# A change to a kernel

A Trainium2 kernel in raw Bass. Each change is traced through the code before it is run; then its result is given, and at the end why.

## The kernel

This version passes the check below. Parts that the changes do not touch are left out, as marked.

~~~python
import concourse.bass as bass
from concourse import mybir
from contextlib import ExitStack
fp32 = mybir.dt.float32
bf16 = mybir.dt.bfloat16
i32 = mybir.dt.int32
u32 = mybir.dt.uint32
ALU = mybir.AluOpType
ACT = mybir.ActivationFunctionType
AX = mybir.AxisListType
def gps_layer(nc, x, src_col, src_row, edge_attr, u_in, W1, b1, W2, b2, WqkvT, bqkv, WprojT, bproj, temperature,
              routerT, ew1, eb1, ew2, eb2, out):
    N, C = x.shape
    P = 125
    T = N // P
    EA = edge_attr.shape[1]
    ET = src_col.shape[1]
    CH = 16
# ... lines 19 to 21 left out
    TW = 80
    TROWS = 3328
    SR = 16
    OR = 32
# ... lines 26 to 30 left out
    H = temperature.shape[0]
    D = C // H
    E = ew1.shape[0]
    OFF = 16
    QC = OFF * D // 128
    LF = 16 + D + 1
# ... lines 37 to 39 left out
    REG = N + 128
    NS = 2 * N // 128 + E
    BATCHES = ((0, 6), (6, 12), (12, 17), (17, 22), (22, T))
    XF = C + 2
    F = EA + 1
# ... lines 45 to 53 left out
    with ctx:
        def sb(name, shape, dt=fp32):
            return ctx.enter_context(nc.sbuf_tensor(name, shape, dt))
        def sem(name):
            return ctx.enter_context(nc.semaphore(name))
        tables = [nc.dram_tensor(f"edge_sums{k}", (TROWS, TW), fp32, kind="Internal").ap() for k in range(G4)]
        hpre_dram = nc.dram_tensor("hpre_rows", (T * 128, MC * P), fp32, kind="Internal").ap()
        routed = nc.dram_tensor("routed_rows", (E * REG + 128, XF), fp32, kind="Internal").ap()
# ... lines 62 to 70 left out
        edges = sb("edges", [128, 2, CH, F])
        same = sb("same", [128, SR, 128])
        sums = sb("sums", [128, OR, TW])
# ... lines 74 to 103 left out
        pad_rows = sb("pad_rows", [128, XF])
        row_idx = sb("row_idx", [128, 2, T], u32)
        pad_row = sb("pad_row", [1, E], i32)
# ... lines 107 to 149 left out
        ml = carve([2 * LF, H // 2, 2 * VW])
        attnT = carve([128, 2, KC, P])
        ssq = carve([P, 2, H])
        nm = carve([P, 2, H])
        r2 = carve([P, 2, H])
        rr = carve([P, 2, H])
        rq = carve([P, 2, H])
        rq2 = carve([P, 2, H])
        ry = carve([P, 2, H])
        r1_off[0] = 0
        xl_all = carve([128, T, XF])
        hpre2 = carve([128, 2, MC * P])
        after_xl = r1_off[0]
        aggT = carve([EA + 1, T * P])
        cinv = carve([P, T])
        cmax = carve([P, T])
        hs = carve([128, 2, MC * P])
        tokr = carve([128, 2, KC * P])
        st2 = carve([P, 2, 6])
        mv2 = carve([P, 2, 2])
        sd2 = carve([P, 2, 1])
        eps_col = carve([P, 1])
        rs2 = carve([P, 2, 1])
        lg = carve([P, T, E])
        shifted = carve([P, T, E])
        rest = carve([P, T, E])
        pick = carve([P, T, E])
        most = max(t1 - t0 for t0, t1 in BATCHES)
        chosen = carve([P, 2, T, E])
        both = carve([P, E * most])
        upto = carve([P, E * most])
        picked = carve([P, 2, most, E])
        rows_f = carve([P, 2, most])
        keeps = {n_: carve([P, E * n_]) for n_ in sorted({t1 - t0 for t0, t1 in BATCHES})}
# ... lines 184 to 190 stand in the diff
        e_pad = carve([128, E])
        e_end = carve([128, E])
        past = carve([128, NS, E])
        pasts = carve([128, NS, E])
        exp_f = carve([128, NS])
        row_f = carve([128, NS])
        r1_off[0] = after_xl
        xs = carve([128, SB, XF])
        xsT = carve([128, 2, C])
        hT = carve([128, 2, C])
        w1_now = carve([128, 2, KC, C])
        ys = carve([128, SB, C])
        y_idx = carve([128, SB], u32)
        FT = 5
        rank8 = sb("rank8", [P, E])
        NW = E * KC * C
        r2t = sb("r2t", [128, 2 * NW])
        bias_more = r2t[0:NBR, T * C:T * C + C]
        brest = r2t[0:NBR, T * C + C:T * C + 2 * C]
        bparts = r2t[0:NBR, T * C + 2 * C:T * C + 2 * C + 3 * C // 2].bitcast(bf16).rearrange("p (a c) -> p a c", a=3)
        zero_rows = r1[:, 0:TROWS // 128 * TW]
        x_dev = mq[0:P, :, :, :].rearrange("p g c e -> p (g c e)")[:, 0:XC * C].rearrange("p (t c) -> p t c", t=XC)
        phi_m = r2t[:, 0:(H // 2) * QC * 128].rearrange("p (g n) -> p g n", g=H // 2)
        phi = r2t[0:P, 0:2 * H * OFF * D].rearrange("p (u h o d) -> p u h o d", u=2, h=H, o=OFF)
        ew1_s = r2t[:, 0:NW].rearrange("p (k n) -> p k n", k=KC)
        ew2_s = r2t[:, NW:2 * NW].rearrange("p (k n) -> p k n", k=KC)
        ps = ctx.enter_context(nc.psum_tensor("ps", [128, 8 * BANK], fp32))
        def bank(b, parts=128, a=0, z=BANK):
            return ps[0:parts, b * BANK + a:b * BANK + z]
        gate = sem("gate")
        src_loaded = sem("src_loaded")
        x_loaded = [sem(f"x_loaded{c}") for c in range(T // XC)]
        b_loaded = sem("b_loaded")
        wqkv_loaded = sem("wqkv_loaded")
# ... lines 225 to 242 left out
        mean_ready = sem("mean_ready")
# ... lines 244 to 280 left out
        qinv_ready = sem("qinv_ready")
        qroot_ready = sem("qroot_ready")
        qdup_ready = sem("qdup_ready")
        qlin_ready = sem("qlin_ready")
        qphi_ready = [sem(f"qphi_ready{h}") for h in range(2)]
        qlast_ready = sem("qlast_ready")
        NJ = H + 2
        grp_ps = [sem(f"grp_ps{j}") for j in range(2)]
        grp_ready = [sem(f"grp_ready{j}") for j in range(2)]
        y_added = sem("y_added")
        yT_ready = sem("yT_ready")
        y_ps = sem("y_ps")
        attn_ready = sem("attn_ready")
        attnT_ps = sem("attnT_ps")
        attnT_ready = sem("attnT_ready")
        proj_ps = sem("proj_ps")
        x1_ready = sem("x1_ready")
        ew_loaded = sem("ew_loaded")
        hpre_back = [sem(f"hpre_back{h}") for h in range(2)]
        ha_ps = sem("ha_ps")
        hsum_ready = sem("hsum_ready")
        hs_ready = sem("hs_ready")
        gnn_ps = sem("gnn_ps")
        x2_ready = sem("x2_ready")
        var2_ready = sem("var2_ready")
        sd2_ready = sem("sd2_ready")
        xl_ready = sem("xl_ready")
        tok_ps = sem("tok_ps")
        tokr_ready = sem("tokr_ready")
        lg_ps = sem("lg_ps")
        lg_ready = sem("lg_ready")
        sh_ready = sem("sh_ready")
        ex_ready = sem("ex_ready")
        mask_ready = sem("mask_ready")
# ... lines 315 to 330 stand in the diff
        xsT_ready = sem("xsT_ready")
        eh_ps = sem("eh_ps")
        hT_ready = sem("hT_ready")
        w1_copied = sem("w1_copied")
        ey_ps = sem("ey_ps")
        ys_ready = sem("ys_ready")
        idx_ready = sem("idx_ready")
        ys_stored = [sem(f"ys_stored{h}") for h in range(SB)]
        yb_loaded = [sem(f"yb_loaded{g}") for g in range(T // FT)]
        yb_added = sem("yb_added")
        stored = sem("stored")
        block = ctx.enter_context(nc.Block())
        PARTS = ((0, 112), (112, P))
        def wait(eng, s, n):
            if not (isinstance(n, int) and n <= 0):
                eng.wait_ge(s, n)
        def hold(eng, s, n):
            if isinstance(n, int):
                wait(eng, s, n)
            else:
                eng.wait_ge(s, n)
                eng.sem_inc(gate)
        def tiles(body, behind, between=()):
            between = dict(between)
            for t in range(T + behind):
                if t in between:
                    between[t]()
                body(t, t % 2, t // 2)
        def table_sb(k):
            w = (srow[:, 0, :].bitcast(fp32), srow[:, 1, :].bitcast(fp32), same[:, :, :].rearrange("p r c -> p (r c)"),
                 edges[:, :, :, :].rearrange("p h c f -> p (h c f)"))[k]
            return w[0:P, 0:T * TW].rearrange("p (t f) -> p t f", t=T)
        def edge_sum(j):
            return j // CH, j // CH % 2, j % CH
# ... lines 365 to 380 left out
        def outputs_of(g):
            if g < 2:
                at_ = (srow[:, :, :].rearrange("p h c -> p (h c)").bitcast(fp32), sums[:, :, :].rearrange("p r f -> p (r f)"))[g]
# ... lines 384 to 399 left out
        def overlapped(v, u, h0, nh, off):
            w = v[:, u, h0:h0 + nh, off:]
            return bass.AP(w.tensor, w.offset, [w.ap[0], [2 * D, nh], [1, OFF - off], [1, D]])
# ... lines 403 to 405 left out
        def _(sp):
# ... lines 407 to 410 left out
            def load_edges(c):
                wait(sp, dedup_ps, CH // G4 * (c - 1))
                sp.dma_start(edges[:, c % 2, :, 0:EA], edge_attr.rearrange("(p j) f -> p j f", p=128)[:, c * CH:(c + 1) * CH, :]
# ... lines 414 to 439 left out
            load_late(w1x[:, :, :], W1[0:C, :].rearrange("(k p) n -> p k n", p=128))
            load_late(w1a[0:EA, :], W1[C:C + EA, :])
            load_late(w1u[:, :], W1[C + EA:C + EA + 128, :])
            load_late(w1a[EA:EA + 1, :], b1.rearrange("(a n) -> a n", a=1))
            load_late(u0[:, :], u_in[0:1, :].rearrange("a p -> p a"), slow=True)
            for k in range(KC):
                load_late(b1_cols[:, k, :], eb1[:, k * 128:(k + 1) * 128].rearrange("e p -> p e"), slow=True)
            load_late(temp[:, :], temperature.rearrange("(a n) -> a n", a=1).to_broadcast([P, H]))
            load_late(wproj[:, :, :], WprojT.rearrange("(k p) n -> p k n", p=128))
            load_late(w2s[:, :, :], W2.rearrange("(k p) n -> p k n", p=128))
            load_late(wr[:, :, :], routerT.rearrange("(k p) n -> p k n", p=128))
            for c in range(4, NCH):
                load_rows(c)
                load_edges(c)
            sp.wait_ge(same_ready, ET)
            sp.wait_ge(dedup_ps, NGR)
            for k in range(G4):
                sp.wait_ge(added[k], 16 * NGR)
                for a, z in PARTS:
                    sp.dma_start(table_sb(k)[a:z], tables[k][0:N, :].rearrange("(p t) f -> p t f", p=P)[a:z]).then_inc(tables_back[k], 16)
            hv = hpre_dram.rearrange("(t p) c -> t p c", p=128)
            def load_hpre(t, u, k):
                if not inside(t):
                    return
                wait(sp, hsum_ready, t - 1)
                sp.dma_start(hpre2[:, u, :], hv[bass.ds(t, 1), :, :].rearrange("a p c -> (a p) c")).then_inc(hpre_back[u], 16)
            sp.wait_ge(x1_ready, T)
            sp.wait_ge(hpre_stored[0], 16 * (T // 2 + 1))
            sp.wait_ge(hpre_stored[1], 16 * (T // 2))
            load_hpre(0, 0, 0)
            load_hpre(1, 1, 0)
            for k in range(KC):
                for dst, w in ((ew1_s, ew1), (ew2_s, ew2)):
# ... lines 473 to 492 stand in the diff
                    wait(sp, ys_ready, s - (SB - 1))
                    wait(sp, idx_ready, s - (SB - 1))
                    sp.dma_start(xs[:, h, :], routed[bass.ds(row, 128), :]).then_inc(xs_loaded[h], 16)
            steps(sp, load_steps, SB, 0)
            for h in range(SB):
                sp.wait_ge(ys_stored[h], 16 * ((NS - h + SB - 1) // SB))
            sp.wait_ge(ey_ps, NS)
            for g in range(T // FT):
                for a, z in PARTS:
                    sp.dma_start(outputs_of(g)[a:z, 0, :, :], youts[0:N, :]
                                 .rearrange("(p t) c -> p t c", p=P)[a:z, g * FT:(g + 1) * FT, :]).then_inc(yb_loaded[g], 16)
            for g in range(0, T // FT, 2):
                sp.wait_ge(yb_added, g + 1)
                for a, z in PARTS:
                    sp.dma_start(out.rearrange("(p t) c -> p t c", p=P)[a:z, g * FT:(g + 1) * FT, :],
                                 x_res[a:z, g * FT:(g + 1) * FT, :]).then_inc(stored, 16)
            sp.wait_ge(stored, 32 * (T // FT))
        @block.gpsimd
        def _(pool):
            n = [0]
            def iota(v, pattern, cm=0):
                pool.iota(v, pattern, base=0, channel_multiplier=cm,
                          allow_small_or_imprecise_dtypes=True).then_inc(consts, 1)
            pool.memset(edges[:, :, :, EA:F], 1.0).then_inc(edges_one, 1)
            pool.memset(zeros[:, :], 0.0).then_inc(consts, 1)
            pool.iota(spare_row[:, :], [[0, 1]], base=N, channel_multiplier=1,
                      allow_small_or_imprecise_dtypes=True).then_inc(consts, 1)
            pool.memset(below[:, :], 1.0).then_inc(consts, 1)
            pool.memset(ones[:, :], 1.0).then_inc(consts, 1)
            pool.memset(ident[:, :], 0.0).then_inc(consts, 1)
            pool.memset(upper[:, :], -1.0).then_inc(consts, 1)
            pool.iota(rank8[:, :], [[-1, E]], base=E, channel_multiplier=0,
                      allow_small_or_imprecise_dtypes=True).then_inc(consts, 1)
            iota(dst_row[:, :], [[1, T]], T)
            iota(reg_start[:, :], [[REG, E]])
            iota(step_row[:, :], [[128, NS]])
            pool.memset(pad_rows[:, 0:C + 1], 0.0).then_inc(consts, 1)
            pool.memset(bias_more[:, :], 0.0).then_inc(bias_zeroed, 1)
            pool.iota(pad_rows[:, C + 1:XF], [[0, 1]], base=2 * N, channel_multiplier=1,
# ... lines 532 to 541 left out
            pool.affine_select(out=sq_half[:, :], in_=sq_half[:, :], compare_op=ALU.is_ge, fill=0.5, base=-D,
                               pattern=[[0, 1]], channel_multiplier=1).then_inc(consts, 1)
            for lo, w in ((2 * LF - 1, SC2), (LF + 16, 1.0), (LF, SC4), (LF - 1, SC2), (16, 1.0)):
                pool.affine_select(out=mask[:, :], in_=mask[:, :], compare_op=ALU.is_ge, fill=w, base=-lo,
                                   pattern=[[0, 2 * VE]], channel_multiplier=1).then_inc(pool_step, 1)
                n[0] += 1
                pool.wait_ge(pool_step, n[0])
            pool.affine_select(out=mask[:, 0:VE], in_=mask[:, 0:VE], compare_op=ALU.is_ge, fill=0.0, base=LF - 1,
                               pattern=[[0, VE]], channel_multiplier=-1).then_inc(consts, 1)
            pool.affine_select(out=mask[:, VE:2 * VE], in_=mask[:, VE:2 * VE], compare_op=ALU.is_ge, fill=0.0, base=-LF,
                               pattern=[[0, VE]], channel_multiplier=1).then_inc(consts, 1)
            def pool_link(ins):
                n[0] += 1
                ins.then_inc(pool_step, 1)
                pool.wait_ge(pool_step, n[0])
            pool.memset(ones3[:, :], 1.0).then_inc(ones_ready, 1)
            pool.memset(ones3w[:, :], 1.0).then_inc(ones_ready, 1)
            pool_link(pool.memset(vn[:, :, :, :], 0.0))
            pool.memset(vr[:, :, :, :], 0.0).then_inc(mix_init, 1)
            pool.memset(vn[:, :, :, D:VE], 1.0 / N).then_inc(mix_init, 1)
            pool.memset(last[:, :, :, LF - 1:LF], 1.0).then_inc(mix_init, 1)
            pool.sem_inc(mix_init)
            for g in range(NGR):
                if g % (CH // G4) == 0:
                    pool.wait_ge(addr_ready, g // (CH // G4) + 1)
                pool.wait_ge(sums_ready, g + 1)
                for k in range(G4):
                    j = g * G4 + k
                    if g == 0:
                        pool.wait_ge(tables_zeroed[k], 16)
                    wait(pool, added[k], 16 * g)
                    pool.indirect_dma_start(out=tables[k], out_offset=bass.IndirectOffsetOnAxis(ap=addr[:, j:j + 1], axis=0),
                                            in_=sums[:, j % OR, :], in_offset=None, compute_op=ALU.add).then_inc(added[k], 16)
            pool.wait_ge(x1_ready, T)
# ... lines 576 to 595 stand in the diff
            def scatter_outputs(sts):
                for s, h, nth in filter(some, sts):
                    hold(pool, ys_ready, s + 1)
                    hold(pool, idx_ready, s + 1)
                    pool.indirect_dma_start(out=youts, out_offset=bass.IndirectOffsetOnAxis(ap=y_idx[:, h:h + 1], axis=0),
                                            in_=ys[:, h, :], in_offset=None, bounds_check=2 * N - 1, oob_is_err=False).then_inc(ys_stored[h], 16)
            steps(pool, scatter_outputs, SB, 0)
        @block.scalar
        def _(act):
            def load(dst, s, done):
                act.dma_start(dst, s).then_inc(done, 16)
            load(bias_rows[0:3, :], bqkv.rearrange("(a n) -> a n", a=3), b_loaded)
            load(bias_rows[3:4, :], bproj.rearrange("(a n) -> a n", a=1), b_loaded)
            load(bias_rows[4:4 + E, :], eb1, b_loaded)
            load(bias_rows[4 + E:4 + 2 * E, :], eb2, b_loaded)
            act.wait_ge(bias_zeroed, 1)
            load(bias_more[3:4, :], b2.rearrange("(a n) -> a n", a=1), b_loaded)
            xv = x.rearrange("(p t) c -> p t c", p=P)
            for a, z in PARTS:
                load(x_res[a:z, 0:XC, :], xv[a:z, 0:XC, :], x_loaded[0])
            load(wqkv[:, :, :], WqkvT.rearrange("(k p) n -> p k n", p=128), wqkv_loaded)
            def sums_copy(g):
                b, c0 = dedup_at(g)
                act.wait_ge(dedup_ps, g + 1)
                wait(act, added[G4 - 1], 16 * (g - OR // G4 + 2))
                r0 = g % (OR // G4) * G4
                act.activation(sums[:, r0:r0 + G4, 0:F], bank(b, 128, c0, c0 + G4 * F).rearrange("p (k f) -> p k f", k=G4),
                               ACT.Copy).then_inc(sums_ready, 1)
            def x_sums(c):
                act.wait_ge(x_loaded[c], 32)
                for t in range(c * XC, (c + 1) * XC):
                    act.activation(x_dev[:, t % XC, :], x_res[:, t, :], ACT.Copy, accum_out=x_sum[:, t:t + 1]).then_inc(x_stats, 1)
                act.wait_ge(x_stats, c * (2 * XC + 2) + XC)
                here = slice(c * XC, (c + 1) * XC)
                act.activation(neg_mean[:, here], x_sum[:, here], ACT.Copy, scale=-1.0 / C).then_inc(x_stats, 1)
            def x_squares(c):
# ... lines 632 to 637 left out
                act.activation(rstd[:, here], rstd[:, here], ACT.Copy, scale=1.0 / C, bias=LN_EPS).then_inc(x_stats, 1)
# ... lines 639 to 649 left out
            def xT_copy(t, u):
# ... lines 651 to 654 left out
                act.activation(xT[:, u, :, :], bank(0, 128, 0, KC * P).rearrange("p (k c) -> p k c", k=KC),
                               ACT.Copy).then_inc(xT_ready, 1)
            def pass1(t, u, k):
                if inside(t):
# ... lines 659 to 662 left out
                    act.activation(kdup[:, u, :, :].rearrange("p h (a d) -> p h a d", a=2),
                                   bank(1 + u, P, 0, C).rearrange("p (h d) -> p h d", h=H).unsqueeze(2)
                                   .to_broadcast([P, H, 2, D]), ACT.Copy).then_inc(kdup_ready, 1)
                    wait(act, m_added, t - 1)
                    act.activation(vn[:, u, :, 0:D], bank(1 + u, P, C, 2 * C).rearrange("p (h d) -> p h d", h=H),
                                   ACT.Copy, scale=1.0 / N).then_inc(vn_ready, 1)
# ... lines 669 to 671 left out
                    act.activation(xT_all[:, :, bass.ds(t * P, P)], xT[:, u, :, :], ACT.Copy).then_inc(xT_kept, 1)
# ... lines 673 to 696 left out
            def attn_copy(t, u):
# ... lines 698 to 700 left out
                act.activation(attnT[:, u, :, :], bank(7, 128, 0, KC * P).rearrange("p (k c) -> p k c", k=KC),
                               ACT.Copy).then_inc(attnT_ready, 1)
            def pass2(t, u, k):
                if inside(t):
                    for j in range(NJ):
                        rows = 2 * LF if j == H else 128
                        if j < NJ - 1:
                            wait(act, grp_ps[j % 2], split(t, j))
                            wait(act, y_added, t * (H // 2 + 1) + max(j // 2 - 1, 0))
                            act.activation(phT[0:rows, j // 2 % 2 * 2 + j % 2, :], bank(1 + j % 2, rows, 0, QC * P),
                                           ACT.Copy).then_inc(grp_ready[j % 2], 1)
                        else:
                            wait(act, grp_ps[j % 2], split(t, j))
                            wait(act, hpre_stored[u], k * 16)
                            act.activation(hpre[:, u, :], bank(1 + j % 2, 128, 0, MC * P), ACT.Copy).then_inc(grp_ready[j % 2], 1)
                            hold(act, grp_ready[j % 2], split(t, j))
                            act.dma_start(hpre_dram[bass.ds(t * 128, 128), :], hpre[:, u, :]).then_inc(hpre_stored[u], 16)
                        for g in pass2_groups(t)[{5: 0, 7: 1, 8: 2}.get(j, NGR):][:1]:
                            sums_copy(g)
                        if j == 2:
                            q_square(t + 2, u)
                        if j == 4:
                            q_root(t + 2, u)
                        if j == 5:
                            attn_copy(t - 1, 1 - u)
                else:
                    attn_copy(t - 1, 1 - u)
            for t in range(2):
                q_square(t, t)
                q_root(t, t)
            tiles(pass2, 2)
            for b in range(NBK):
                nb = min(BPB, T - b * BPB) * P
                act.wait_ge(aggT_ps, b + 1)
                act.activation(aggT[0:EA, b * BPB * P:b * BPB * P + nb], bank((0, 7, 5, 6)[b % 4], EA, 0, nb),
                               ACT.Copy).then_inc(aggT_ready, 1)
            def relu(t, u):
                if not inside(t):
                    return
                wait(act, hsum_ready, t + 1)
                act.activation(hs[:, u, :], hs[:, u, :], ACT.Relu).then_inc(hs_ready, 1)
            def sd(t, u):
                if not inside(t):
                    return
                wait(act, var2_ready, t + 1)
                act.activation(sd2[:, u, :], mv2[:, u, 1:2], ACT.Sqrt, bias=eps_col[:, 0:1]).then_inc(sd2_ready, 1)
            def tok_copy(t, u):
                if not inside(t):
                    return
                wait(act, tok_ps, t + 1)
                wait(act, lg_ps, t - 1)
# ... lines 752 to 762 stand in the diff
                tok_copy(t - 3, 1 - u)
            def exps(b):
                t0, t1 = BATCHES[b]
                act.wait_ge(sh_ready, 2 * b + 2)
# ... lines 767 to 772 stand in the diff
                s, h, nth = st
                wait(act, xs_ps, s + 1)
                wait(act, eh_ps, s - 1)
                act.activation(xsT[:, h % 2, :], bank(h % 2, 128, 0, C), ACT.Copy).then_inc(xsT_ready, 1)
            def gelu(st):
                if not some(st):
                    return
                s, h, nth = st
                wait(act, eh_ps, s + 1)
                wait(act, ey_ps, s - 1)
                for k in range(KC):
                    z = act.activation(hT[:, h % 2, k * 128:(k + 1) * 128], bank(2 + h % 2, 128, k * 128, (k + 1) * 128), ACT.Gelu,
                                       bias=step_bias[:, k, bass.ds(s, 1)])
                z.then_inc(hT_ready, 1)
            def expert_steps(sts):
                for st in sts:
                    xsT_copy(step_at(st, 2))
                    gelu(step_at(st, 1))
            xsT_copy((0, 0, 0))
            xsT_copy((1, 1, 0))
            act.wait_ge(table_ready, 1)
            gelu((0, 0, 0))
            steps(act, expert_steps, SB, 2)
            for h in range(SB):
                act.wait_ge(ys_stored[h], 16 * ((NS - h + SB - 1) // SB))
            act.wait_ge(ey_ps, NS)
            for g in range(T // FT):
                for a, z in PARTS:
                    act.dma_start(outputs_of(g)[a:z, 1, :, :], youts[N:2 * N, :]
                                 .rearrange("(p t) c -> p t c", p=P)[a:z, g * FT:(g + 1) * FT, :]).then_inc(yb_loaded[g], 16)
            for g in range(1, T // FT, 2):
                act.wait_ge(yb_added, g + 1)
                for a, z in PARTS:
                    act.dma_start(out.rearrange("(p t) c -> p t c", p=P)[a:z, g * FT:(g + 1) * FT, :],
                                 x_res[a:z, g * FT:(g + 1) * FT, :]).then_inc(stored, 16)
        @block.tensor
        def _(pe):
            mm = pe.matmul
            def dedup(g):
# ... lines 812 to 816 left out
                for k in range(G4):
                    j = g * G4 + k
                    m = mm(bank(b, 128, c0 + k * F, c0 + (k + 1) * F), lhsT=same[:, j % SR, :], rhs=edges[:, h, j % CH, :],
# ... lines 820 to 898 left out
            def group(t, u, j):
# ... lines 900 to 914 left out
                else:
                    for c in range(MC):
                        for kk in range(KC):
                            m = mm(bank(1 + j % 2, 128, c * P, (c + 1) * P), lhsT=w1x[:, kk, c * 128:(c + 1) * 128],
                                   rhs=xT_all[:, kk, bass.ds(t * P, P)], start=(kk == 0), stop=(kk == KC - 1))
# ... lines 920 to 1003 left out
            pe.wait_ge(mean_ready, 1)
# ... lines 1005 to 1011 left out
            def ha(t, u):
# ... lines 1013 to 1015 left out
                for m in range(MC):
                    z = mm(bank(1 + u, 128, m * P, (m + 1) * P), lhsT=w1a[:, m * 128:(m + 1) * 128], rhs=aggT[:, bass.ds(t * P, P)],
# ... lines 1018 to 1023 left out
                wait(pe, x2_ready, t - 1)
                for m in range(MC):
                    z = mm(bank(3 + u, P, 0, C), lhsT=hs[:, u, m * P:(m + 1) * P], rhs=w2s[:, m, :], start=(m == 0),
                           stop=(m == MC - 1))
                z.then_inc(gnn_ps, 1)
            def tok_T(t, u):
                if not inside(t):
                    return
                wait(pe, xl_ready, t + 1)
                wait(pe, tokr_ready, t)
                for k in range(KC):
                    m = pe.transpose(bank(5, 128, k * P, (k + 1) * P), xl_all[0:P, t, k * 128:(k + 1) * 128], ident[0:P, 0:P])
                m.then_inc(tok_ps, 1)
            def router(t, u):
                if not inside(t):
                    return
                wait(pe, tokr_ready, t + 1)
                wait(pe, lg_ready, t)
                for k in range(KC):
                    m = mm(bank(6, P, 0, E), lhsT=tokr[:, u, k * P:(k + 1) * P], rhs=wr[:, k, :], start=(k == 0), stop=(k == KC - 1))
                m.then_inc(lg_ps, 1)
            def gnn(t, u, k):
                ha(t, u)
                layer2(t - 1, 1 - u)
                tok_T(t - 3, 1 - u)
                router(t - 4, u)
            def ranks(b):
                t0, t1 = BATCHES[b]
                n_ = t1 - t0
                pe.wait_ge(mask_ready, b + 1)
                here = bank(0, P, 0, n_ * E)
                mm(here, lhsT=upper[:, :], rhs=both[:, 0:E * n_].rearrange("p (e t) -> p t e", e=E), start=True, stop=False)
                mm(here, lhsT=ones[0:P, 0:P], rhs=upto[:, 0:E * n_].rearrange("p (e t) -> p t e", e=E), start=False, stop=False)
                mm(here, lhsT=ones[0:P, 0:P], rhs=carry.unsqueeze(1).to_broadcast([P, n_, E]), start=False, stop=True
# ... lines 1058 to 1064 stand in the diff
            def xs_T(st):
                if not some(st):
                    return
                s, h, nth = st
                wait(pe, xs_loaded[h], nth * 16 + 16)
                wait(pe, xsT_ready, s - 1)
                for k in range(KC):
                    m = pe.transpose(bank(h % 2, 128, k * 128, (k + 1) * 128), xs[:, h, k * 128:(k + 1) * 128], ident[:, :])
                m.then_inc(xs_ps, 1)
            def layer(dst, xt, w, bias_row, col):
                for k in range(KC):
                    mm(dst, lhsT=xt[:, k * 128:(k + 1) * 128], rhs=w[:, k, bass.ds(col, C)], start=(k == 0), stop=False)
                return mm(dst, lhsT=ones3w[:, :], rhs=bias3[:, bias_row:bias_row + E, :].rearrange("p e c -> p (e c)")[:, bass.ds(col, C)],
                          start=False, stop=True)
            def expert_of(st):
                return pe.value_load(exp_i[0:1, bass.ds(st[0], 1)], min_val=0, max_val=(E - 1) * C) if some(st) else None
            def hidden(st):
                if not some(st):
                    return
                s, h, nth = st
                wait(pe, xsT_ready, s + 1)
                hold(pe, hT_ready, s - 1)
                wait(pe, w1_copied, s + 1)
                for m in range(KC):
                    for k in range(KC):
                        z = mm(bank(2 + h % 2, 128, m * 128, (m + 1) * 128), lhsT=w1_now[:, h % 2, k, m * 128:(m + 1) * 128],
                               rhs=xsT[:, h % 2, k * 128:(k + 1) * 128], start=(k == 0), stop=(k == KC - 1))
                z.then_inc(eh_ps, 1)
            def output(st, col):
                if not some(st):
                    return
                s, h, nth = st
                wait(pe, hT_ready, s + 1)
                hold(pe, ys_ready, s - 1)
# ... lines 1099 to 1111 left out
        def _(v):
            n = [0]
            def link(ins):
                n[0] += 1
                ins.then_inc(dve_step, 1)
                v.wait_ge(dve_step, n[0])
            v.memset(zero_rows, 0.0).then_inc(zero_ready, 1)
            v.memset(sums[:, :, F:TW], 0.0).then_inc(sums_zeroed, 1)
# ... lines 1120 to 1124 left out
            def compare(g):
# ... lines 1126 to 1130 left out
                for j in range(g * G4, (g + 1) * G4):
                    v.scalar_tensor_tensor(same[:, j % SR, :], srow[:, h, j % CH * 128:(j % CH + 1) * 128], src_f[:, j:j + 1],
# ... lines 1133 to 1152 left out
            def xn_of(t, u):
# ... lines 1154 to 1157 left out
                v.tensor_scalar(xn[:, u, :], x_res[:, bass.ds(t, 1), :].rearrange("p a c -> p (a c)"),
                                neg_mean[:, bass.ds(t, 1)], rstd[:, bass.ds(t, 1)], ALU.add, ALU.mult).then_inc(xn_ready, 1)
# ... lines 1160 to 1193 left out
            def xr(t, u):
# ... lines 1195 to 1197 left out
                v.tensor_copy(xT[:, u, :, :], xT_all[:, :, bass.ds(t * P, P)]).then_inc(xr_ready, 1)
# ... lines 1199 to 1233 left out
            def x1(t, u):
# ... lines 1235 to 1237 left out
                xv = x_res[:, bass.ds(t, 1), :].rearrange("p a c -> p (a c)")
# ... lines 1239 to 1302 left out
            v.tensor_tensor(acc[:, :, 0:EA], acc[:, :, 0:EA], cinv.unsqueeze(2).to_broadcast([P, T, EA]), ALU.mult).then_inc(mean_ready, 1)
# ... lines 1304 to 1319 left out
            def xl_of(t, u):
# ... lines 1321 to 1323 left out
                if t == 0:
                    v.wait_ge(rows_clear, 1)
                link(v.reciprocal(rs2[:, u, :], sd2[:, u, :]))
                v.tensor_scalar(xl_all[0:P, t, 0:C], x_res[:, t, :], mv2[:, u, 0:1], rs2[:, u, :], ALU.subtract, ALU.mult).then_inc(xl_ready, 1)
            def lg_of(t, u):
# ... lines 1329 to 1331 left out
                v.tensor_copy(lg[:, bass.ds(t, 1), :].rearrange("p a c -> p (a c)"), bank(6, P, 0, E)).then_inc(lg_ready, 1)
            def gnn(t, u, k):
                hsum(t, u, k)
                x2_of(t - 1, 1 - u)
                xl_of(t - 2, u)
                lg_of(t - 4, u)
            def wide(a):
                return a.unsqueeze(2).to_broadcast([P, a.shape[1], E])
            def lead(b):
                t0, t1 = BATCHES[b]
                n_ = t1 - t0
                r_, z_, k_ = red[:, 0:n_], shifted[:, 0:n_, :], pick[:, 0:n_, :]
                v.wait_ge(lg_ready, t1)
                link(v.tensor_reduce(r_, lg[:, t0:t1, :], AX.X, ALU.max))
                link(v.tensor_tensor(z_, lg[:, t0:t1, :], wide(r_), ALU.subtract))
                first_of(z_, k_, r_, chosen[:, 0, t0:t1, :], n_)
            def first_of(z_, k_, r_, out_, n_):
                link(v.scalar_tensor_tensor(k_, z_, 0.0, rank8[:, :].unsqueeze(1).to_broadcast([P, n_, E]),
                                            ALU.is_equal, ALU.mult))
                link(v.tensor_reduce(r_, k_, AX.X, ALU.max))
                link(v.tensor_tensor(out_, k_, wide(r_), ALU.is_equal))
            def follow(b):
                t0, t1 = BATCHES[b]
                n_ = t1 - t0
                r_, z_, w_, k_ = red[:, 0:n_], shifted[:, 0:n_, :], rest[:, 0:n_, :], pick[:, 0:n_, :]
                one, two = chosen[:, 0, t0:t1, :], chosen[:, 1, t0:t1, :]
                link(v.scalar_tensor_tensor(w_, one, -1e30, z_, ALU.mult, ALU.add))
                v.tensor_reduce(runner[:, t0:t1], w_, AX.X, ALU.max).then_inc(sh_ready, 1)
                v.wait_ge(sh_ready, 2 * b + 1)
                link(v.tensor_tensor(w_, w_, wide(runner[:, t0:t1]), ALU.subtract))
                v.sem_inc(sh_ready)
                first_of(w_, k_, r_, two, n_)
                link(v.tensor_tensor(both[:, 0:E * n_].rearrange("p (e t) -> p e t", e=E), one.rearrange("p t e -> p e t"), two.rearrange("p t e -> p e t"), ALU.add))
                v.tensor_tensor_scan(upto[:, 0:E * n_], keeps[n_], both[:, 0:E * n_], 0.0, ALU.mult, ALU.add).then_inc(mask_ready, 1)
            def weights(b):
                t0, t1 = BATCHES[b]
# ... lines 1368 to 1376 stand in the diff
                v.tensor_tensor(twin[:, :, C], runner[:, t0:t1], r_, ALU.mult)
                v.tensor_scalar(twin[:, :, C + 1], dst_row[:, t0:t1], float(N), None, ALU.add)
            def place(b):
                t0, t1 = BATCHES[b]
                n_ = t1 - t0
                pk = picked[:, :, 0:n_, :]
                v.wait_ge(ranks_ps, b + 1)
                link(v.tensor_tensor(pk, bank(0, P, 0, n_ * E).rearrange("p (t e) -> p t e", e=E).unsqueeze(1)
                                     .to_broadcast([P, 2, n_, E]), chosen[:, :, t0:t1, :], ALU.mult))
                link(v.tensor_reduce(rows_f[:, :, 0:n_], pk, AX.X, ALU.add))
                v.tensor_copy(row_idx[0:P, :, t0:t1], rows_f[:, :, 0:n_]).then_inc(meta_ready, 1)
                v.wait_ge(meta_ready, b + 1)
                v.tensor_tensor(carry, carry, upto[:, 0:E * n_].rearrange("p (e t) -> p e t", e=E)[:, :, n_ - 1], ALU.add).then_inc(carried, 1)
                v.wait_ge(carried, b + 1)
            link(v.memset(eps_col, LN_EPS))
            for keep in keeps.values():
# ... lines 1393 to 1400 stand in the diff
            def routing(at):
                for when, part, b in between:
                    if when == at:
                        part(b)
            tiles(gnn, 4, [(at, lambda at=at: routing(at)) for at in range(T + 4)])
            last_b = len(BATCHES) - 1
            lead(last_b)
# ... lines 1408 to 1414 stand in the diff
            link(v.tensor_scalar(e_i, e_n, 127.0, None, ALU.add))
            link(v.tensor_scalar(e_i, e_i, -128, None, ALU.bitwise_and))
            link(v.tensor_copy(e_pad, e_i))
            link(v.tensor_tensor_scan(e_end, ones[:, 0:E], e_pad, 0.0, ALU.mult, ALU.add))
            link(v.tensor_tensor(past, step_row[:, :].unsqueeze(2).to_broadcast([128, NS, E]),
                                 e_end.unsqueeze(1).to_broadcast([128, NS, E]), ALU.is_ge))
            link(v.tensor_reduce(exp_f, past, AX.X, ALU.add))
            link(v.tensor_tensor(pasts, past, e_pad.unsqueeze(1).to_broadcast([128, NS, E]), ALU.mult))
            link(v.tensor_reduce(row_f, pasts, AX.X, ALU.add))
            link(v.tensor_tensor(row_f, step_row[:, :], row_f, ALU.subtract))
            link(v.scalar_tensor_tensor(row_f, exp_f, float(REG), row_f, ALU.mult, ALU.add))
            link(v.tensor_scalar(row_f, row_f, float(E * REG), None, ALU.min))
            link(v.tensor_copy(row_i[:, :], row_f[0:1, :]))
            link(v.tensor_tensor(pasts[:, :, 1:E], past[:, :, 0:E - 1], past[:, :, 1:E], ALU.subtract))
            link(v.tensor_scalar(pasts[:, :, 0:1], past[:, :, 0:1], -1.0, 1.0, ALU.mult, ALU.add))
            for k in range(KC):
                link(v.tensor_tensor(past, pasts, b1_cols[:, k, :].unsqueeze(1).to_broadcast([128, NS, E]), ALU.mult))
                link(v.tensor_reduce(step_bias[:, k, :], past, AX.X, ALU.add))
            link(v.tensor_scalar(exp_f, exp_f, float(E - 1), float(C), ALU.min, ALU.mult))
            v.tensor_copy(exp_i[:, :], exp_f[0:1, :]).then_inc(table_ready, 1)
            def w1_copy(st):
                if not some(st):
                    return
                s, h, nth = st
                col = v.value_load(exp_i[0:1, bass.ds(s, 1)], min_val=0, max_val=(E - 1) * C)
                wait(v, eh_ps, s - 1)
                v.tensor_copy(w1_now[:, h % 2, :, :], ew1_s[:, :, bass.ds(col, C)]).then_inc(w1_copied, 1)
            def output_rows(st):
                if not some(st):
                    return
                s, h, nth = st
                wait(v, xs_loaded[h], nth * 16 + 16)
                wait(v, ys_stored[h], nth * 16)
                v.tensor_copy(y_idx[:, h:h + 1], xs[:, h, C + 1:XF]).then_inc(idx_ready, 1)
# ... lines 1449 to 1499 left out
~~~

## The check

Each version is built for the chip and then run in the instruction-level simulator with its race detector on. The run must end, and the outputs must be finite and agree with the reference within bounds. A version can fail by a data race, a semaphore race, a deadlock, NaN or inf, wrong values, a read of memory that it has not written, or a refusal by the build. The simulator fills memory that was never written with NaN and refuses most reads of bytes that still belong to an earlier tile.

## Change 1, to the kernel above

~~~diff
--- before.py
+++ after.py
@@ -184,7 +184,8 @@
         carry = carve([P, E])
         runner = carve([P, T])
         red = carve([P, T])
-        second_rows = (same[:, :, :].rearrange("p r c -> p (r c)"), edges[:, :, :, :].rearrange("p h c f -> p (h c f)"))
+        second_rows = (same[:, :, :].rearrange("p r c -> p (r c)"), edges[:, :, :, :].rearrange("p h c f -> p (h c f)"),
+                       sums[:, :, :].rearrange("p r f -> p (r f)"))
         second_rows = [w[:, 0:most * XF].rearrange("p (t f) -> p t f", t=most) for w in second_rows]
         e_n = carve([128, E])
         e_i = carve([128, E], i32)
@@ -315,16 +316,13 @@
         ranks_ps = sem("ranks_ps")
         meta_ready = sem("meta_ready")
         rows_clear = sem("rows_clear")
-        idx_clear = sem("idx_clear")
         second_kept = sem("second_kept")
         pads_put = sem("pads_put")
         residual = sem("residual")
         table_ready = sem("table_ready")
-        routed_rows = [sem(f"routed_rows{c}") for c in range(2)]
-        spare_filled = sem("spare_filled")
+        routed_rows = [sem(f"routed_rows{c}") for c in range(1 + len(second_rows))]
         pads_ready = sem("pads_ready")
         totals_ps = sem("totals_ps")
-        carry_ready = sem("carry_ready")
         carried = sem("carried")
         xs_loaded = [sem(f"xs_loaded{h}") for h in range(SB)]
         xs_ps = sem("xs_ps")
@@ -473,20 +471,20 @@
                     sp.dma_start(dst[:, k, :].rearrange("p (e n) -> p e n", e=E),
                                  w.rearrange("e (k p) n -> k p e n", p=128)[k]).then_inc(ew_loaded, 16)
             sp.wait_ge(consts, 19)
-            sp.dma_start(routed[E * REG:E * REG + 128, :], pad_rows[:, :]).then_inc(spare_filled, 16)
+            sp.dma_start(routed[E * REG:E * REG + 128, :], pad_rows[:, :]).then_inc(pads_put, 16)
             for t in (2, 3):
                 load_hpre(t, t % 2, 0)
             for t in range(4, T):
                 load_hpre(t, t % 2, 0)
             sp.wait_ge(pads_ready, 1)
-            for e in range(E):
+            for e in range(0, E, 2):
                 row = sp.value_load(pad_row[0:1, e:e + 1], min_val=0, max_val=E * REG - 128)
                 sp.dma_start(routed[bass.ds(row, 128), :], pad_rows[:, :]).then_inc(pads_put, 16)
             sp.wait_ge(table_ready, 1)
-            for c in range(2):
-                sp.wait_ge(routed_rows[c], 16 * T)
-            sp.wait_ge(spare_filled, 16)
-            sp.wait_ge(pads_put, 16 * E)
+            sp.wait_ge(routed_rows[0], 16 * T)
+            for k in range(len(second_rows)):
+                sp.wait_ge(routed_rows[1 + k], 16 * sum(t1 - t0 for t0, t1 in BATCHES[k::len(second_rows)]))
+            sp.wait_ge(pads_put, 16 * (E + 1))
             def load_steps(sts):
                 for s, h, nth in filter(some, sts):
                     row = sp.value_load(row_i[0:1, bass.ds(s, 1)], min_val=0, max_val=E * REG)
@@ -576,20 +574,20 @@
             pool.memset(aggT[EA:EA + 1, :], 1.0).then_inc(agg_one, 1)
             pool.wait_ge(hpre_stored[0], 16 * (T // 2 + 1))
             pool.wait_ge(hpre_stored[1], 16 * (T // 2))
+            pool.wait_ge(mean_ready, 1)
             pool.memset(xl_all[96:128, :, :], 0.0).then_inc(rows_clear, 1)
-            pool.wait_ge(mean_ready, 1)
-            for b in range(2):
+            for b in range(len(second_rows)):
                 pool.memset(second_rows[b][96:128, :, :], 0.0).then_inc(rows_clear, 1)
             for b, (t0, t1) in enumerate(BATCHES):
                 pool.wait_ge(meta_ready, b + 1)
                 pool.wait_ge(second_kept, t1)
                 for c in range(2):
                     for t in range(t0, t1):
-                        rows = xl_all[:, t, :] if c == 0 else second_rows[b % 2][:, t - t0, :]
+                        rows = xl_all[:, t, :] if c == 0 else second_rows[b % len(second_rows)][:, t - t0, :]
                         pool.indirect_dma_start(out=routed,
                                                 out_offset=bass.IndirectOffsetOnAxis(ap=row_idx[:, c, t:t + 1], axis=0),
                                                 in_=rows, in_offset=None, bounds_check=E * REG + 127,
-                                                oob_is_err=False).then_inc(routed_rows[c], 16)
+                                                oob_is_err=False).then_inc(routed_rows[c * (1 + b % len(second_rows))], 16)
             for g in range(T // FT):
                 xv = x_res[:, g * FT:(g + 1) * FT, :]
                 pool.tensor_tensor(xv, xv, xl_all[0:P, g * FT:(g + 1) * FT, 0:C], ALU.add).then_inc(residual, 1)
@@ -752,11 +750,11 @@
                 act.activation(tokr[:, u, :], bank(5, 128, 0, KC * P), ACT.Copy).then_inc(tokr_ready, 1)
                 b = next(b for b, (t0, t1) in enumerate(BATCHES) if t < t1)
                 if t == 0:
-                    act.wait_ge(rows_clear, 3)
-                if t == BATCHES[b][0] and b >= 2:
-                    act.wait_ge(routed_rows[1], 16 * BATCHES[b - 2][1])
+                    act.wait_ge(rows_clear, 1 + len(second_rows))
+                if t == BATCHES[b][0] and b >= len(second_rows):
+                    act.wait_ge(routed_rows[1 + b % len(second_rows)], 16 * (BATCHES[b - len(second_rows)][1] - BATCHES[b - len(second_rows)][0]))
                 wait(act, xl_ready, t + 1)
-                act.activation(second_rows[b % 2][0:P, t - BATCHES[b][0], 0:C], xl_all[0:P, t, 0:C], ACT.Copy).then_inc(second_kept, 1)
+                act.activation(second_rows[b % len(second_rows)][0:P, t - BATCHES[b][0], 0:C], xl_all[0:P, t, 0:C], ACT.Copy).then_inc(second_kept, 1)
             def gnn(t, u, k):
                 relu(t, u)
                 sd(t - 1, 1 - u)
@@ -767,6 +765,10 @@
                 act.activation(runner[:, t0:t1], runner[:, t0:t1], ACT.Exp).then_inc(ex_ready, 1)
             tiles(gnn, 4, [(t1 + 6, lambda b=b: exps(b)) for b, (t0, t1) in enumerate(BATCHES[:-1])])
             exps(len(BATCHES) - 1)
+            act.wait_ge(pads_ready, 1)
+            for e in range(1, E, 2):
+                row = act.value_load(pad_row[0:1, e:e + 1], min_val=0, max_val=E * REG - 128)
+                act.dma_start(routed[bass.ds(row, 128), :], pad_rows[:, :]).then_inc(pads_put, 16)
             def xsT_copy(st):
                 if not some(st):
                     return
@@ -1058,7 +1060,7 @@
                    ).then_inc(ranks_ps, 1)
             tiles(gnn, 4, [(t1 + 6, lambda b=b: ranks(b)) for b, (t0, t1) in enumerate(BATCHES[:-1])])
             ranks(len(BATCHES) - 1)
-            pe.wait_ge(carry_ready, 1)
+            pe.wait_ge(carried, len(BATCHES))
             mm(bank(7, 128, 0, E), lhsT=ones[0:P, :], rhs=carry, start=True, stop=True).then_inc(totals_ps, 1)
             pe.wait_ge(table_ready, 1)
             pe.wait_ge(ew_loaded, 16 * 2 * KC)
@@ -1368,9 +1370,9 @@
                 r_ = red[:, 0:t1 - t0]
                 v.wait_ge(ex_ready, b + 1)
                 link(v.tensor_scalar(r_, runner[:, t0:t1], 1.0, 1e-12, ALU.add, ALU.max))
-                if b >= 2:
-                    v.wait_ge(routed_rows[1], 16 * BATCHES[b - 2][1])
-                twin = second_rows[b % 2][0:P, 0:t1 - t0, :]
+                if b >= len(second_rows):
+                    v.wait_ge(routed_rows[1 + b % len(second_rows)], 16 * (BATCHES[b - len(second_rows)][1] - BATCHES[b - len(second_rows)][0]))
+                twin = second_rows[b % len(second_rows)][0:P, 0:t1 - t0, :]
                 link(v.reciprocal(r_, r_))
                 v.tensor_copy(xl_all[0:P, t0:t1, C], r_)
                 v.tensor_copy(xl_all[0:P, t0:t1, C + 1], dst_row[:, t0:t1])
@@ -1393,8 +1395,7 @@
                 link(v.memset(keep, 1.0))
                 link(v.memset(keep.rearrange("p (e t) -> p e t", e=E)[:, :, 0:1], 0.0))
             link(v.tensor_scalar(carry, reg_start[0:P, :], ident[0:P, 0:1], None, ALU.mult))
-            v.memset(row_idx[:, :, :], 1 << 20).then_inc(idx_clear, 1)
-            v.wait_ge(idx_clear, 1)
+            link(v.memset(row_idx[:, :, :], 1 << 20))
             between = []
             for b, (t0, t1) in enumerate(BATCHES[:-1]):
                 between += [(t1 + 4, lead, b), (t1 + 5, follow, b), (t1 + 6, weights, b), (min(t1 + 7, T + 3), place, b)]
@@ -1408,7 +1409,6 @@
             follow(last_b)
             weights(last_b)
             place(last_b)
-            v.sem_inc(carry_ready)
             v.wait_ge(totals_ps, 1)
             v.tensor_copy(pad_row[:, :], bank(7, 1, 0, E)).then_inc(pads_ready, 1)
             link(v.tensor_tensor(e_n, bank(7, 128, 0, E), reg_start[:, :], ALU.subtract))
~~~

### Trace

1. The hunks in order.
- `second_rows` gains a third view, over `sums`.
- Semaphores: `idx_clear`, `spare_filled` and `carry_ready` go; `routed_rows` becomes one per slot plus one.
- SP: the spare write raises `pads_put`; SP writes even pads only; new totals.
- Pool: the `mean_ready` wait moves above the `xl_all` memset; three slot memsets; slot and semaphore indices modulo 3.
- ACT: `rows_clear` reaches 4; the slot reuse wait changes; odd pads are loaded and sent from ACT.
- PE: waits `carried` instead of `carry_ready`.
- DVE: twin reuse wait; `row_idx` memset linked; `sem_inc(carry_ready)` removed.

2. Shapes. `BATCHES` has sizes 6, 6, 5, 5 and `T - 22`. The value of `N` is not printed, but `TROWS = 3328`, `FT = 5` and the `hpre_stored` counts (`T // 2 + 1` even, `T // 2` odd) fit T = 25, so the last size is 3 and `most` is 6. `sums` holds 32 × 80 = 2560 fp32 per partition; `same` holds 16 × 128 = 2048. The slice needs 6 × (C + 2). The `same` slot already holds that many, and `sums` is larger, so the view fits. Nothing is newly allocated. Four semaphores in `routed_rows` replace two, three others go: net one fewer.

3. Who still uses `sums` when Pool clears it? Earlier writes are `v.memset(sums[:, :, F:TW]...)` and ACT's `sums_copy`; readers are the accumulating DMAs with `then_inc(added[k], 16)`. Pool now has `pool.wait_ge(mean_ready, 1)` before all the memsets. `mean_ready` comes from the DVE multiply of `acc`, built from the tables; SP loads those only after `sp.wait_ge(added[k], 16 * NGR)`. The DVE lines waiting on `tables_back` are left out, but the previous code needed the same ordering for `same` and `edges`, which `table_sb` itself fills. Pool had also awaited `sums_ready` for every ACT copy. All DMA reads of `sums` are thus finished before the clear.

4. Does ACT or DVE write the third slot before the clear ends? ACT at t = 0 waits `rows_clear` for 4: one for `xl_all`, three for slots. DVE writes columns C and C+1 in `weights(b)` after `ex_ready` reaches b + 1; `exps(0)` runs at loop position 12, after `tok_copy(0)` at position 3, so DVE inherits that wait. `xl_of(0)` waits for 1, which the first Pool memset supplies; the Pool queue is FIFO and `xl_all` is the first counted. Closed.

5. Can the moved `mean_ready` wait lock Pool? DVE issues that multiply before the loop holding `xl_of`, so it does not wait for `rows_clear` first. The `agg_one` memset remains above the wait. `xl_all` is merely cleared later, and its first DVE writer waits. No cycle.

6. Slot reuse by hand. Batch 0 → slot 0, `routed_rows[1]`, 6 DMAs, 96. Batch 1 → `routed_rows[2]`, 96. Batch 2 → `routed_rows[3]`, 80. Batch 3 reuses slot 0: ACT at t = 17 and DVE in `weights(3)` wait `routed_rows[1]` ≥ 16 × 6 = 96. Batch 4 reuses slot 1 and waits `routed_rows[2]` ≥ 96. Could batch 3's increments fill the 96 early? Its DMAs need `meta_ready` 4 and `second_kept` 22, both after those waits. All increments up to 96 are therefore from batch 0, and 96 is their full sum, which meets the Trainium skill's DMA warning that partial counts say nothing about landed bytes.

7. The index `c * (1 + b % 3)` gives 0 for c = 0 and 1, 2, 3 for c = 1. SP's final totals: slot 0 has 6 + 5 = 11 → 176; slot 1 has 6 + 3 = 9 → 144; slot 2 has 5 → 80; `routed_rows[0]` 16 × 25 = 400. `BATCHES[k::3]` produces the same sums. No wait is too large.

8. Deadlock in the loop? ACT waits at t = 17, loop position 20, for batch 0, whose `place(0)` is at position 13; at t = 22, position 25, for batch 1, placed at 19. Both precede; Pool needs only `second_kept` 6 and 12 for them.

9. Final use of `sums`: `outputs_of(1)` overwrites it. SP issues that after its own waits on every `routed_rows`. ACT issues its half after `ys_stored`, which follows `xs_loaded`, issued by SP after the same waits. The new slot's reads are therefore done on both paths. Other users of `sums` in left-out lines cannot be checked.

10. Pads. Indices `range(0, E, 2)` and `range(1, E, 2)` cover every expert once. `pads_put` gets the spare write plus E pads: 16 × (E + 1), the only awaited value, so mixing SP and ACT increments is harmless. Destinations: pad e starts at e × REG plus a count of at most N, and REG = N + 128, so 128 rows stay in the region; the spare rows begin at E × REG. The queues write disjoint rows, and real tokens go below the pad start.

11. ACT's sources. `pad_row` is written by DVE with `then_inc(pads_ready, 1)`, and ACT waits it before `value_load`. `pad_rows` is written by Pool under `consts`; ACT has no printed `consts` wait here. Is it ordered? Pool's later instructions pass waits on `pool_step`, and Pool goes on to `rows_clear`, which ACT awaited at t = 0; the Trainium skill gives GpSimd's queue as strict FIFO per core, every core having to finish for completion. Also, `pads_ready` follows DVE's use of `reg_start` and the whole chain after `consts`. Ordered in practice, on partly unprinted waits.

12. Can ACT stall? It waits `pads_ready` after `exps(last)`; DVE needs `ex_ready` 5 for `weights(last_b)`, already issued, then `place`, `carried` 5, PE's totals, the copy. ACT owes nothing in between. SP waits for ACT's pads, which need only DVE. No cycle.

13. `carried`: each `place` increments it once on the `carry` update, so 5 means the final value; the matmul then reads finished data. The removed `sem_inc` stood directly after the same wait. `link(v.memset(row_idx...))` still completes before DVE continues; Pool reads `row_idx` only after `meta_ready`.

14. Weighing. No printed line leads to a fault. The riskiest new access is the third slot in `sums`; `pool.wait_ge(mean_ready, 1)` above the memsets closes it at the front, SP's `routed_rows` waits at the back. Residual risk is a hidden user of `sums`, or the ordering of ACT's `pad_rows` read being seen as a race. The forecast is a pass.

Verdict before the run: it passes the check (chance of passing: 86 in 100).

### Result

The version passed the check. It also gave the right result on a Trainium2 chip.

## Why change 1 passed

A near version failed with a semaphore race:

~~~text
SemaphoreRace: Activation (I-4623) waits for semaphore $222 routed_rows1 >= 96, which can be met by Pool (I-2490) (incremented it to 16), Pool (I-2493) (incremented it to 32), Pool (I-2496) (incremented it to 48), Pool (I-2499) (incremented it to 64), Pool (I-2502) (incremented it to 80), Pool (I-2505) (incremented it to 96) and also by Pool (I-2528) (incremented it to 112), Pool (I-2531) (incremented it to 128), Pool (I-2534) (incremented it to 144), Pool (I-2537) (incremented it to 160), Pool (I-2540) (incremented it to 176), Pool (I-2543) (incremented it to 192): on hardware the wait may pass after either.
~~~

From that version to this one (the hunks that bear on the fault; one other is left out):

~~~diff
--- before.py
+++ after.py
@@ -321,5 +321,5 @@
         residual = sem("residual")
         table_ready = sem("table_ready")
-        routed_rows = [sem(f"routed_rows{c}") for c in range(2)]
+        routed_rows = [sem(f"routed_rows{c}") for c in range(1 + len(second_rows))]
         pads_ready = sem("pads_ready")
         totals_ps = sem("totals_ps")
@@ -587,5 +588,5 @@
                                                 out_offset=bass.IndirectOffsetOnAxis(ap=row_idx[:, c, t:t + 1], axis=0),
                                                 in_=rows, in_offset=None, bounds_check=E * REG + 127,
-                                                oob_is_err=False).then_inc(routed_rows[c], 16)
+                                                oob_is_err=False).then_inc(routed_rows[c * (1 + b % len(second_rows))], 16)
             for g in range(T // FT):
                 xv = x_res[:, g * FT:(g + 1) * FT, :]
@@ -752,5 +753,5 @@
                     act.wait_ge(rows_clear, 1 + len(second_rows))
                 if t == BATCHES[b][0] and b >= len(second_rows):
-                    act.wait_ge(routed_rows[1], 16 * BATCHES[b - len(second_rows)][1])
+                    act.wait_ge(routed_rows[1 + b % len(second_rows)], 16 * (BATCHES[b - len(second_rows)][1] - BATCHES[b - len(second_rows)][0]))
                 wait(act, xl_ready, t + 1)
                 act.activation(second_rows[b % len(second_rows)][0:P, t - BATCHES[b][0], 0:C], xl_all[0:P, t, 0:C], ACT.Copy).then_inc(second_kept, 1)
@@ -1371,5 +1372,5 @@
                 link(v.tensor_scalar(r_, runner[:, t0:t1], 1.0, 1e-12, ALU.add, ALU.max))
                 if b >= len(second_rows):
-                    v.wait_ge(routed_rows[1], 16 * BATCHES[b - len(second_rows)][1])
+                    v.wait_ge(routed_rows[1 + b % len(second_rows)], 16 * (BATCHES[b - len(second_rows)][1] - BATCHES[b - len(second_rows)][0]))
                 twin = second_rows[b % len(second_rows)][0:P, 0:t1 - t0, :]
                 link(v.reciprocal(r_, r_))
~~~

The weak point is reuse of a second-copy slot. ACT waits at t = 17, loop position 20, to overwrite slot 0, read by batch 0's six DMAs. With three slots, batch 1's DMAs, on slot 1, can already be issued: `exps(1)` is at position 18 and `place(1)` at 19, both before that wait.

The near version counted all slots on `routed_rows[1]`. Its message shows this: batch 0 raises `routed_rows1` to 96, and six more Pool increments, 112 to 192, can also meet ACT's `>= 96`. The skill's DMA page gives the same rule: DMAs in flight that share a semaphore may fill the count before the earlier one has landed. Harm on a chip would be overwriting a slot still being read; not run.

`then_inc(routed_rows[c * (1 + b % len(second_rows))], 16)` separates the slots. Slot 0's next increments come from batch 3, which needs `second_kept` 22 and `meta_ready` 4, both after the waits.

The two-slot kernel also shared one semaphore. There ACT's wait for 96 stood at t = 12, position 15, before `exps(1)` at 18, on which batch 1's DMAs depend, and DVE's `weights(2)` followed ACT through `ex_ready` 3.

The trace in hindsight. The forecast was right. Step 6 decided it: slot 0's semaphore receives 96 from batch 0, and batch 3 cannot add to it until both waits have passed. Recounted, step 7's totals hold too: 176, 144, 80 and 400. Step 8 placed the waits at positions 20 and 25, where the shared count would have broken, though it tested only for deadlock. Step 2 inferred T = 25. Steps 3, 9 and 11 leaned partly on unprinted lines. The pass settles, for the simulator, the doubts about hidden users of `sums` and about ACT's `pad_rows` read; the chip run shows only a right result.

To carry over. When a ring of DMA source buffers is deepened, check at each reuse wait whether later slots' DMAs can already be in flight on the same semaphore; a cumulative count that was safe at depth two may not identify the older batch.
